# A change to a kernel

A Trainium2 kernel in raw Bass. Each change is traced through the code before it is run; then its result is given, and at the end why.

## The inputs

From the reference program:

~~~python
kernel_name = 'mk_gnn_preln_d1_gnn_r8_6d8190'
_drawn_inputs = setup_inputs
def setup_inputs(seed: int=0):
    np.random.seed(seed)
    _w = jnp.asarray
    def _rec_inputs():
        import jax
        import jax.numpy as jnp
        _gk = jax.random.key(seed)
        x = -0.0006008 + 1.001 * jax.random.normal(jax.random.fold_in(_gk, 1), (6250, 256), jnp.float32)
        _s = jax.random.randint(jax.random.fold_in(_gk, 2), (50000,), 0, 6250, jnp.int32)
        _d = jax.random.randint(jax.random.fold_in(_gk, 3), (50000,), 0, 6250, jnp.int32)
        _loop = jnp.arange(6250, dtype=jnp.int32)
        src = jnp.concatenate([_s, _d, _loop])
        dst = jnp.concatenate([_d, _s, _loop])
        _o = jnp.argsort(dst, stable=True)
        src = src[_o]
        dst = dst[_o]
        edge_attr_256 = -0.000128692 + 0.999872 * jax.random.normal(jax.random.fold_in(_gk, 12), (106250, 256), jnp.float32)
        return (x, src, dst, edge_attr_256)
    x, src, dst, edge_attr_256 = _rec_inputs()
    def _L0_gnn_setup():
        import jax, jax.numpy as jnp
        import numpy as np
        N_NODES = 1250
        N_EDGES = 20000
        D_IN = 256
        D_EDGE = 256
        D_HID = 256
        D_OUT = 256
        key = jax.random.key(seed)
        ks = jax.random.split(key, 12)
        s = 1.0 / np.sqrt(D_IN)
        se = 1.0 / np.sqrt(D_EDGE)
        sh = 1.0 / np.sqrt(D_HID)
        return {'nfeat': jax.random.normal(ks[0], (N_NODES, D_IN), dtype=jnp.float32), 'efeat': jax.random.normal(ks[1], (N_EDGES, D_EDGE), dtype=jnp.float32), 'src': jax.random.randint(ks[2], (N_EDGES,), 0, N_NODES, dtype=jnp.int32), 'dst': jax.random.randint(ks[3], (N_EDGES,), 0, N_NODES, dtype=jnp.int32), 'Wq': jax.random.uniform(ks[4], (D_IN, D_HID), jnp.float32, -s, s), 'bq': jax.random.uniform(ks[5], (D_HID,), jnp.float32, -s, s), 'Wk': jax.random.uniform(ks[6], (D_IN, D_HID), jnp.float32, -s, s), 'bk': jax.random.uniform(ks[7], (D_HID,), jnp.float32, -s, s), 'We': jax.random.uniform(ks[8], (D_EDGE, D_HID), jnp.float32, -se, se), 'be': jax.random.uniform(ks[9], (D_HID,), jnp.float32, -se, se), 'Wr': jax.random.uniform(ks[10], (D_HID, D_OUT), jnp.float32, -sh, sh), 'br': jax.random.uniform(ks[11], (D_OUT,), jnp.float32, -sh, sh)}
    _L0_gnn_all = _L0_gnn_setup()
    _L0_gnn_in = {k: v for k, v in _L0_gnn_all.items() if k in ('Wq', 'bq', 'Wk', 'bk', 'We', 'be', 'Wr', 'br')}
    del _L0_gnn_all
    return {'x': x, 'src': src, 'dst': dst, 'edge_attr_256': edge_attr_256, 'L0_gnn_Wq': _L0_gnn_in['Wq'], 'L0_gnn_bq': _L0_gnn_in['bq'], 'L0_gnn_Wk': _L0_gnn_in['Wk'], 'L0_gnn_bk': _L0_gnn_in['bk'], 'L0_gnn_We': _L0_gnn_in['We'], 'L0_gnn_be': _L0_gnn_in['be'], 'L0_gnn_Wr': _L0_gnn_in['Wr'], 'L0_gnn_br': _L0_gnn_in['br']}
def setup_inputs(seed=0):
    import zlib
    import numpy as np
    out = dict(_drawn_inputs(seed))
    spreads = {}
    factors = {'L0_gnn_br': 6.673}
    for name, (base, spread) in spreads.items():
        noise = np.random.default_rng([zlib.crc32(name.encode()), seed]).standard_normal(out[name].shape)
        drawn = base * np.exp(spread * noise) if base else spread * noise
        out[name] = jnp.asarray(drawn.astype(out[name].dtype))
    for name, factor in factors.items():
        out[name] = (out[name] * factor).astype(out[name].dtype)
    return out
~~~

## The kernel

This version passes the check below. Parts that the changes do not touch are left out, as marked.

~~~python
import numpy as np
import concourse.bass as bass
from concourse import mybir
from contextlib import ExitStack
LANES = 128
NODES = 6250
EDGES = 106250
D = 256
HALVES = D // LANES
BLOCKS = 52
ROWS = BLOCKS * LANES
TILES = 4
GROUP = TILES * LANES
GROUPS = -(-EDGES // GROUP)
UNROLL = 4
BODIES = GROUPS // UNROLL
CHUNKS = 2
GPART = GROUPS // CHUNKS
WIN = 48
PASSES = -(-NODES // WIN)
NO_NODE = -1
EPS = 1e-5
NODE_BLOCKS = 50
NODE_PAIRS = NODE_BLOCKS // 2
FIRST_PAIRS = 2
PAIR_ORDER = tuple(range(FIRST_PAIRS, NODE_PAIRS)) + tuple(range(FIRST_PAIRS))
BLOCK_ORDER = tuple(2 * v + i for v in PAIR_ORDER for i in range(2))
EDGE_PAIRS = TILES // 2
ALL_PAIRS = NODE_PAIRS + EDGE_PAIRS
ALL_BLOCKS = 2 * ALL_PAIRS
NORM_PARTS = ((0, 4), (4, 8), (8, 16), (16, 28), (28, 40), (40, NODE_BLOCKS), (NODE_BLOCKS, ALL_BLOCKS))
# ... lines 32 to 36 left out
Q_SPAN = 2 * LANES - WIN
CLEAR_AHEAD = 2
CLEAR_BODIES = NODE_BLOCKS - CLEAR_AHEAD
BR_LO = 32
# ... lines 41 to 46 left out
LEAD = 2
WARM_TURNS = 40
WARM_BETWEEN = 8
# ... lines 50 to 57 stand in the diff
OUT_SPAN = (OUT_LAG - 2) * LANES
LAST_TILES = -(-EDGES // LANES) - (GROUPS - 1) * TILES
assert 0 < LAST_TILES < TILES and (PASSES - 1) * WIN >= (OUT_BODIES + 1) * LANES
assert Q_SPAN + WIN <= CLEAR_AHEAD * LANES and CLEAR_BODIES < STATIC_BODIES and PASSES * WIN <= NODE_BLOCKS * LANES
assert BODIES % 2 == 0 and Q_BODIES % 2 == 0 and BLOCKS == BODIES and (PASSES - 1) * WIN >= OUT_BODIES * LANES and len(TAIL) < NRING
assert NODE_BLOCKS * LANES >= PASSES * WIN and Q_BODIES + 2 < STATIC_BODIES
assert STATS_AHEAD + sum(STATS_OF_PAIR) == NODE_BLOCKS
assert EMPTY_BLOCK == NODE_BLOCKS - 1 and EMPTY_BLOCK % 2 == 1 and EMPTY_STEP < NODE_PAIRS - 1
assert GROUPS % UNROLL == 0 and GROUPS % CHUNKS == 0 and PASSES * WIN <= ROWS
def gnn_program(nc, x, dst_groups, dst_lanes, src_lanes, edges, Wq, bq, Wk, bk, We, be, Wr, br, out):
# ... lines 68 to 74 left out
    x_blocks = x.rearrange("(b p) d -> b p d", p=LANES)
# ... lines 76 to 79 left out
    with ctx:
# ... lines 81 to 87 left out
        window_cols = sb("window_cols", [LANES, PASSES * WIN], I16)
        lane_wrap = sb("lane_wrap", [2 * WIN, 1], F32)
        nought = sb("nought", [LANES, 1], F32)
        lane_node = sb("lane_node", [2 * WIN, PASSES], F32)
        lane_raw = lane_node
        lane_id = sb("lane_id", [2 * WIN, 1], F32)
        src_idx = sb("src_idx", [LANES, GROUPS, TILES], I32)
        dst_idx = sb("dst_idx", [LANES, GROUPS, TILES], I32)
        rel_idx = sb("rel_idx", [LANES, GROUPS, TILES], F32)
        rel_g = sb("rel_g", [GPART, CHUNKS, GROUP], I16)
        top_g = sb("top_g", [GPART, CHUNKS], F32)
        low_g = sb("low_g", [GPART, CHUNKS], F32)
        win_g = sb("win_g", [GPART, CHUNKS], F32)
# ... lines 101 to 104 left out
        before = sb("before", [LANES, 1], F32)
        table_of = sb("table_of", [LANES, 1], F32)
        in_order = sb("in_order", [LANES, 1], F32)
        narrow = sb("narrow", [LANES, 1], F32)
# ... lines 109 to 119 left out
        br_rows = sb("br_rows", [LANES, D], F32R)
        br_high = sb("br_high", [BR_LO + 1, D], F32R)
# ... lines 122 to 137 left out
        idx = sb("idx", [LANES, 4, TILES], I32)
        q_win = sb("q_win", [2 * WIN + 2, 4, D], F32R)
        rel_row = sb("rel_row", [2 * WIN, 4, GROUP], I16)
        pick = sb("pick", [2 * WIN + 2, 2, GROUP], F32R)
        send = sb("send", [LANES, 2, TILES, WIN], F32R)
        pre = sb("pre", [LANES, 2, TILES * D], F32)
        m_hi = sb("m_hi", [LANES, 2, TILES * D], F32R)
        m_lo = sb("m_lo", [LANES, 2, TILES * D], F32R)
        x_edge = edge[:, UNROLL - 1].rearrange("p h e -> p (h e)").rearrange("p (t d) -> p t d", d=D)
        x_all = ft[:].rearrange("p h r -> p (h r)").rearrange("p (b d) -> p b d", d=D)
        out_x = pre[:, 0].rearrange("p (s d) -> p s d", d=D)
        result = pre[:, 1].rearrange("p (s d) -> p s d", d=D)
        k_out = k_rows[:, 0:2].rearrange("p s t d -> p (s t d)").rearrange("p (v n) -> p v n", n=2 * D)
        q_parts = m_hi[:].rearrange("p s (b d) -> p b s d", d=D)
        dst_g = pre[0:GPART, 0, :].bitcast(I32).rearrange("p (c e) -> p c e", c=CHUNKS)
        w_raw = k_rows[:, 2].rearrange("p t d -> p (t d)").rearrange("p (h n) -> p h n", h=HALVES)
        we_raw = k_rows[:, 3, 0:HALVES]
        wr_raw = k_rows[:, 3, HALVES:2 * HALVES]
        sum_rows = sb("sum_rows", [LANES, 2, D], F32)
        bias_raw = sb("bias_raw", [1, 3, D], F32)
        br_raw = sum_rows[:, 0, :]
        xq, hq = hn[:, 0, :], hn[:, 1, :]
        q_next = hn[:, 2:4, :].bitcast(F32R)
        def pair_ring(own, more):
            own = own[:].rearrange("p (a b) d -> p a (b d)", a=2)
            more = more.rearrange("p (a n) -> p a n", a=2)
            return (own[:, 0], own[:, 1], more[:, 0], more[:, 1])
        pair_hi, pair_lo = pair_ring(hT_hi, m_lo[:, 0]), pair_ring(hT_lo, m_lo[:, 1])
        body_base, ahead = win_f, spans
        gap = rel_g[0:2 * WIN, 0, :]
# ... lines 168 to 179 left out
        s_brload = sem("output_bias_loaded")
# ... lines 181 to 183 left out
        s_rel = sem("rel_stored")
        s_prep = sem("prep_step")
# ... lines 186 to 194 left out
        s_blank = sem("bias_operands_blank")
# ... lines 196 to 198 left out
        s_bhi = sem("bias_hi_ready")
        s_blo = sem("bias_lo_ready")
# ... lines 201 to 213 left out
        s_hT = sem("h_transposed")
# ... lines 215 to 232 left out
        s_edge = [sem(f"edge_loaded_{u}") for u in range(UNROLL)]
        s_row = [sem(f"rel_row_loaded_{u}") for u in range(UNROLL)]
        s_win = [sem(f"q_window_loaded_{u}") for u in range(UNROLL)]
        s_rows = [sem(f"k_rows_gathered_{u}") for u in range(UNROLL)]
# ... lines 237 to 239 left out
        s_idx = sem("idx_ready")
# ... lines 241 to 251 left out
        s_part = sem("part_ready")
        s_turn = sem("part_transposed")
        s_ft = sem("ft_added")
        s_xo = sem("out_x_loaded")
        s_xtail = sem("tail_x_loaded")
# ... lines 257 to 262 left out
        s_blank_sums = sem("sum_rows_blank")
        s_nought = sem("nought_ready")
        s_go_sp = sem("sync_may_go_on")
        def after(eng, semaphore, n):
            if isinstance(n, int) and n < 0:
                return
            eng.wait_ge(semaphore, n + 1)
        def k_stored(eng, i):
            if i < 0:
                return
            eng.wait_ge(s_kstore[i % NRING], 16 * (i // NRING + 1 + (1 if i == NODE_PAIRS - 1 else 0)))
        def one_block(blocks, b):
            if isinstance(b, int):
# ... lines 276 to 279 left out
        def visit(it, u):
            body, slot = it + u // UNROLL, u % UNROLL
            return body, slot, body * UNROLL + slot, body // BODIES, body % BODIES
        def window_start(eng, w, ps):
            if isinstance(ps, int) and ps == 0:
                return w
            return nc.s_assert_within(eng.snap(w + ps * WIN), 0, NODE_BLOCKS * LANES - WIN, skip_runtime_bounds_check_because=(
                "either there is one pass, or the window table is all zeros"))
        def passes_of(eng):
            eng.wait_ge(s_tab, 1)
            return eng.value_load(more_passes[0:1, 0:1], min_val=0, max_val=PASSES - 1) * BODIES + BODIES
        def pairs_of_passes(eng):
# ... lines 292 to 297 stand in the diff
        def k_place(i, j):
            if i == NODE_PAIRS - 1 and j == 1:
                return p_turn[:, 1, 0:D]
# ... lines 301 to 305 left out
        def _(sp):
            def load_x(c):
                first, end = NORM_PARTS[c]
                for b0, b1 in ((first + FIRST_Q, min(end + FIRST_Q, NODE_BLOCKS)), (0, end - Q_BODIES)):
                    if b0 < b1:
                        sp.dma_start(x_all[:, b0:b1, :], x_blocks[b0:b1].rearrange("b p d -> p b d"))\
                            .then_inc(s_x[c], 16)
            def load_weight(w_ap, dst, loaded):
                sp.dma_start(dst, w_ap.rearrange("(h p) n -> p h n", p=LANES)).then_inc(loaded, 16)
            for c in range(5):
                load_x(c)
            for n, b_ap in enumerate((bq, bk, be)):
                sp.dma_start(bias_raw[:, n, :], b_ap.rearrange("(a n) -> a n", a=1)).then_inc(s_wload, 16)
            sp.wait_ge(s_blank_sums, 1)
            for row in (0, BR_LO):
                sp.dma_start(br_raw[row:row + 1, :], br.rearrange("(a n) -> a n", a=1)).then_inc(s_brload, 16)
            def store_k(i):
                v = PAIR_ORDER[i]
                if i == EMPTY_STEP:
                    after(sp, s_kcopy, 2 * i + 1)
# ... lines 326 to 337 left out
            def load_edge(it, u):
                body, slot, n, _, gb = visit(it, u)
                after(sp, s_elo, n - 4)
                g = gb * UNROLL + slot
                src = edges[g] if isinstance(g, int) else edges[bass.ds(g, 1)].rearrange("a p h e -> (a p) h e")
                sp.dma_start(edge[:, slot], src).then_inc(s_edge[slot], 16)
            for i in range(NODE_PAIRS):
                if i < NODE_PAIRS - 1:
# ... lines 346 to 350 left out
                if i == 4:
                    sp.dma_start(dst_g[:], dst_groups.rearrange("(p c) e -> p c e", c=CHUNKS)).then_inc(s_dst, 16)
# ... lines 353 to 356 left out
                if i == 8:
                    sp.dma_start(src_idx[:], src_lanes).then_inc(s_src, 16)
                if i == 10:
                    load_edge(0, 0)
                if i == 16:
# ... lines 362 to 382 stand in the diff
                after(sp, s_pick, n - 4)
                g = gb * UNROLL + slot
                sp.dma_start(rel_row[:, slot, :], rel_table[bass.ds(g, 1), :].to_broadcast([2 * WIN, GROUP]))\
                    .then_inc(s_row[slot], 16)
            def load_window(it, u):
                body, slot, n, ps, gb = visit(it, u)
                g = gb * UNROLL + slot
                w = sp.value_load(win_tab[0:1, bass.ds(g, 1)], min_val=0, max_val=NODES - WIN)
                w0 = window_start(sp, w, ps)
                after(sp, s_prod, n - 4)
                for s in range(2):
                    sp.dma_start(q_win[s * WIN:(s + 1) * WIN, slot, :].bitcast(F32),
                                 q_table[s, bass.ds(w0, WIN), :].bitcast(F32)).then_inc(s_win[slot], 16)
            def load_next_x(it):
                source = one_block(x_blocks, it + FIRST_Q)
                after(sp, s_hq, it - 1)
                sp.dma_start(xq, source).then_inc(s_xq, 16)
            def store_next_q(it):
                if isinstance(it, int):
                    target = q_blocks[:, it + FIRST_Q].rearrange("s p d -> p s d")
                else:
                    target = q_blocks[:, bass.ds(it + FIRST_Q, 1)].rearrange("s a p d -> (a p) s d")
# ... lines 405 to 426 stand in the diff
                sp.dma_start(out_x[:, 0, :], source).then_inc(s_xo, 16)
            def store_out(it):
                target = one_block(out_blocks, out_block(it))
                after(sp, s_fin, it)
                sp.dma_start(target, result[:, 0, :]).then_inc(s_out, 16)
            def loads(it):
                if not isinstance(it, int):
                    sp.wait_ge(s_qnext, (it - 2) * 16)
                elif it > 2:
                    sp.wait_ge(s_qnext, (min(it, Q_BODIES + 2) - 2) * 16)
                for u in range(UNROLL):
                    if u == 1 and (not isinstance(it, int) or it > 1):
                        store_next_q(it - 2)
                    load_edge(it, u)
                    load_row(it, u)
                    load_window(it, u)
                    if u == 2 and (not isinstance(it, int) or it < Q_BODIES):
                        load_next_x(it)
                    if u == 3:
                        if not isinstance(it, int) or it > 1:
                            store_out(it - 2)
                        load_out_x(it - 1)
            def later_loads(it):
                for u in range(UNROLL):
                    load_edge(it, u)
                    load_row(it, u)
                    load_window(it, u)
                    if u == 3:
                        store_out(it - 2)
                        load_out_x(it - 1)
# ... lines 457 to 462 stand in the diff
            with sp.Fori(STATIC_BODIES, bodies) as it:
                later_loads(it)
            store_out(bodies - 2)
            load_out_x(bodies - 1)
            store_out(bodies - 1)
            for t, b in enumerate(TAIL):
                sp.wait_ge(s_fin, bodies + t + 1)
                sp.dma_start(out_blocks[b], result[:, 1 + t, :]).then_inc(s_tail, 16)
            sp.wait_ge(s_out, bodies * 16)
            sp.sem_inc(s_go_sp, 1)
            sp.wait_ge(s_tail, 16 * len(TAIL))
        @block.gpsimd
        def _(pool):
# ... lines 476 to 481 left out
            nc.gpsimd.iota(lane_raw[:], pattern=[[WIN, PASSES]], base=0, channel_multiplier=1,
# ... lines 483 to 489 left out
            nc.gpsimd.iota(window_cols[:], pattern=[[1, PASSES * WIN]], base=0, channel_multiplier=0,
                           allow_small_or_imprecise_dtypes=True).then_inc(s_later, 1)
            def mean(part):
# ... lines 493 to 496 left out
                nc.gpsimd.tensor_scalar(m, m, -0.5, None, ALU.mult).then_inc(s_mean, 1)
            def variance(part):
# ... lines 499 to 501 left out
                link(nc.gpsimd.tensor_tensor(d, d, d, ALU.mult))
                link(nc.gpsimd.tensor_scalar(d, d, D / 4.0, None, ALU.mult))
                link(nc.gpsimd.tensor_tensor(v, stats[:, blocks, 2], stats[:, blocks, 5], ALU.add))
                link(nc.gpsimd.tensor_tensor(v, d, v, ALU.add))
                nc.gpsimd.tensor_scalar(v, v, 1.0 / D, EPS, ALU.mult, ALU.add).then_inc(s_var, 1)
            def refine(part):
                d, v, r = (norm_of(a, part) for a in (diff, var, rstd))
                pool.wait_ge(s_var, part + 1)
                pool.wait_ge(s_inv, part + 1)
                link(nc.gpsimd.tensor_tensor(d, r, r, ALU.mult))
                link(nc.gpsimd.tensor_tensor(d, d, v, ALU.mult))
                link(nc.gpsimd.tensor_scalar(d, d, -0.5, 1.5, ALU.mult, ALU.add))
                nc.gpsimd.tensor_tensor(r, r, d, ALU.mult).then_inc(s_rstd, 1)
            def later_constants():
                nc.gpsimd.memset(bias_lanes[:].bitcast(F32), 0.0).then_inc(s_blank, 1)
                nc.gpsimd.memset(br_rows[:].bitcast(F32), 0.0).then_inc(s_blank, 1)
                pool.wait_ge(s_blank, 2)
                for row in (0, BR_LO):
                    nc.gpsimd.memset(bias_lanes[row:row + 1, :].bitcast(F32), 1.0).then_inc(s_blank, 1)
                    pool.wait_ge(s_blank, 3 if row == 0 else 4)
                nc.gpsimd.iota(body_base[:], pattern=[[LANES, BODIES], [0, UNROLL]], base=0, channel_multiplier=0,
                               allow_small_or_imprecise_dtypes=True).then_inc(s_later, 1)
            def pool_centre(i):
                k = 2 * i
                pool.wait_ge(s_mean, max(p for p, f in enumerate(FIRST_PAIR) if f <= i) + 1)
                if i in (POOL_FROM, VECTOR_PAIRS.stop):
                    pool.wait_ge(s_hn0, i)
                after(pool, s_hT, i - 2)
                nc.gpsimd.tensor_scalar(hn[:, k % NRING, :], x_rows(k), at(minus_mean, k), 0.0,
                                        ALU.add, ALU.max).then_inc(s_hn0, 1)
            for part in range(3):
                mean(part)
                if part > 0:
                    refine(part - 1)
                variance(part)
            def gather_x(tiles):
                if tiles[0] == 0:
                    pool.wait_ge(s_src, 16)
                for j in tiles:
                    nc.gpsimd.indirect_dma_start(
                        out=x_edge[:, j, :], out_offset=None, in_=x,
                        in_offset=bass.IndirectOffsetOnAxis(ap=src_idx[:, 0, j:j + 1], axis=0),
                        engine_sem=s_wrote,
                    ).then_inc(s_xedge, 16)
            for i in range(POOL_FROM, NODE_PAIRS):
                if i == 8:
                    refine(2)
# ... lines 549 to 551 left out
                if i == 11:
                    refine(3)
                if i == 13:
                    mean(4)
                if i == 14:
                    variance(4)
# ... lines 558 to 566 stand in the diff
                if i == 21:
                    refine(5)
                if i == 22:
                    pool.wait_ge(s_mean, NODE_PARTS)
                    pool.wait_ge(s_rstd, NODE_PARTS)
                    nc.gpsimd.tensor_tensor(shift[:, 0:NODE_BLOCKS], minus_mean[:, 0:NODE_BLOCKS],
                                            rstd[:, 0:NODE_BLOCKS], ALU.mult).then_inc(s_shift, 1)
# ... lines 574 to 577 left out
            pool_centre(NODE_PAIRS)
            variance(NODE_PARTS)
            for i in range(NODE_PAIRS + 1, ALL_PAIRS):
                pool_centre(i)
            refine(NODE_PARTS)
            for v in range(NODE_PAIRS - NRING, NODE_PAIRS):
# ... lines 584 to 599 stand in the diff
                        engine_sem=s_wrote,
                    ).then_inc(s_rows[slot], 16)
            for u in range(1, UNROLL):
# ... lines 603 to 608 left out
            bodies = passes_of(pool)
            for it in range(1, STATIC_BODIES):
                for u in range(UNROLL):
                    gather(it, u)
            with pool.Fori(STATIC_BODIES, bodies - 1) as it:
                for u in range(UNROLL):
                    gather(it, u)
            for u in range(UNROLL):
                gather(bodies - 1, u, LAST_TILES if u == UNROLL - 1 else TILES)
        @block.scalar
        def _(act):
# ... lines 620 to 626 left out
            nc.scalar.activation(w_hi[:, :, 0:D], w_raw[:, :, 0:D], ACT.Copy).then_inc(s_wsplit, 1)
            def centre(i, j):
                k = 2 * i + j
                act.wait_ge(s_mean, max(p for p, f in enumerate(FIRST_PAIR) if f <= i) + 1)
                after(act, s_hT, i - 2)
                nc.scalar.activation(hn[:, k % NRING, :], x_rows(k), ACT.Relu,
                                     bias=at(minus_mean, k)).then_inc((s_hn0, s_hn1)[j], 1)
            def h_hi(i):
                after(act, s_hT, i)
                after(act, s_kp, i - NRING)
                nc.scalar.activation(pair_hi[i % NRING], p_turn[:, i % 2, :], ACT.Copy).then_inc(s_hhi, 1)
            def copy_k(i):
                act.wait_ge(s_rstd, max(p for p, f in enumerate(FIRST_PAIR) if f <= i) + 1)
                after(act, s_kp, i if i < NODE_PAIRS else i + 1)
                if i < NODE_PAIRS:
                    k_stored(act, i - NRING)
                elif i == NODE_PAIRS:
                    for v in range(NODE_PAIRS - NRING, NODE_PAIRS):
                        k_stored(act, v)
                if i == EMPTY_STEP:
                    nc.scalar.activation(k_out[:, i % NRING, 0:D], p_sum[:, i % 2, 0:D],
                                         ACT.Copy, scale=at(rstd, 2 * i)).then_inc(s_kcopy, 2)
                    return
                for j in range(2):
                    if i == NODE_PAIRS - 1:
                        after(act, s_kp, i + j)
                    target = (k_out[:, i % NRING, j * D:(j + 1) * D] if i < NODE_PAIRS else
                              k_rows[:, 0, 2 * (i - NODE_PAIRS) + j, :])
                    nc.scalar.activation(target, k_place(i, j),
                                         ACT.Copy, scale=at(rstd, 2 * i + j)).then_inc(s_kcopy, 1)
                    if i == NODE_PAIRS - 1:
                        after(act, s_kcopy, 2 * i + j)
                        act.dma_start(k_blocks[2 * PAIR_ORDER[i] + j], k_out[:, i % NRING, j * D:(j + 1) * D])\
                            .then_inc(s_kstore[i % NRING], 16)
            def first_q_high(v):
                after(act, s_qp, v)
                for j in range(2):
                    nc.scalar.activation(q_parts[:, 2 * v + j, 0], p_first[:, v, j], ACT.Copy,
                                         scale=at(rstd, BLOCK_ORDER.index(2 * v + j))).then_inc(s_qhi, 1)
            def copy_idx(it, u):
                _, slot, n, _, gb = visit(it, u)
                nc.scalar.copy(idx[:, slot, :], src_idx[:, bass.ds(gb * UNROLL + slot, 1), :]
                               .rearrange("p a t -> p (a t)")).then_inc(s_idx, 1)
            def edge_high(it, u):
                body, slot, n, _, _ = visit(it, u)
                act.wait_ge(s_edge[slot], 16 * (body + 1))
                after(act, s_prod, n - 2)
                nc.scalar.activation(edge_hi[:, slot % 2], edge[:, slot], ACT.Copy).then_inc(s_ehi, 1)
            for i in range(2):
                for j in range(2):
                    centre(i, j)
            deviation(0)
            for i in range(NODE_PAIRS):
                h_hi(i)
                if i > 1:
                    copy_k(i - 2)
                if i + 2 < POOL_FROM:
                    centre(i + 2, 0)
                if i + 2 < NODE_PAIRS:
                    centre(i + 2, 1)
                if i in ROOT_STEPS:
                    deviation(ROOT_STEPS.index(i))
                if i == 9:
                    act.wait_ge(s_wload, 16 * 4)
                    nc.scalar.activation(w_hi[:, :, D:2 * D], w_raw[:, :, D:2 * D], ACT.Copy).then_inc(s_wsplit, 1)
                if i == 14:
                    act.wait_ge(s_eload, 16 * 2)
                    nc.scalar.activation(we_hi[:], we_raw[:], ACT.Copy).then_inc(s_esplit, 1)
                if i == 19:
                    nc.scalar.activation(wr_hi[:], wr_raw[:], ACT.Copy).then_inc(s_rsplit, 1)
                if i == 20:
# ... lines 698 to 707 stand in the diff
                h_hi(i)
            def make_pick(it, u):
                body, slot, n, ps, _ = visit(it, u)
                act.wait_ge(s_row[slot], 16 * (body + 1))
                after(act, s_pick, n - 1)
                if not isinstance(it, int):
                    act.sem_inc(s_go_act, 1)
                nc.scalar.activation(gap[:], rel_row[:, slot, :], ACT.Abs, scale=-1.0,
                                     bias=lane_node[:, bass.ds(ps, 1)]).then_inc(s_gap, 1)
                after(act, s_gap, n)
                nc.scalar.activation(pick[0:2 * WIN, slot % 2, :], gap[:], ACT.Relu, bias=1.0, scale=-1.0)\
                    .then_inc(s_pick, 1)
# ... lines 720 to 724 left out
            def take_sum(it, u):
# ... lines 726 to 728 left out
                nc.scalar.activation(sum_rows[0:WIN, slot % 2, :], p_sum[0:WIN, 0, 0:D], ACT.Copy)\
                    .then_inc(s_part, 1)
            def ft_high(it):
                block_cols = bass.ds(out_block(it) * LANES, LANES)
                after(act, s_ft, it * UNROLL - 2)
                after(act, s_outp, it - 1)
                if not isinstance(it, int):
                    act.sem_inc(s_go_act, 1)
                nc.scalar.activation(hT_hi[:, 0, :].rearrange("p (h n) -> p h n", h=HALVES),
                                     ft[:, :, block_cols], ACT.Copy).then_inc(s_fhi, 1)
            def next_h(it):
                after(act, s_hqT, it - 1)
                act.wait_ge(s_xq, (it + 1) * 16)
                if not isinstance(it, int):
# ... lines 743 to 745 left out
            def next_h_high(it):
                after(act, s_hqT, it)
                after(act, s_qnp, it - 1)
                nc.scalar.activation(hT_hi[:, 1, :], p_next, ACT.Copy).then_inc(s_hqhi, 1)
            def next_q_high(it):
                after(act, s_qnp, it)
# ... lines 752 to 760 stand in the diff
                        next_h(it)
                    if u == 1 and q:
                        next_h_high(it)
                    if u == 3 and q:
                        next_q_high(it)
                    message_high(it, u)
# ... lines 767 to 788 stand in the diff
                steps(it, q=it < Q_BODIES)
            with act.Fori(STATIC_BODIES, bodies - 1) as it:
                steps(it)
            def tail_high(t):
                b = TAIL[t]
                nc.scalar.activation(hT_hi[:, 1 + t, :].rearrange("p (h n) -> p h n", h=HALVES),
                                     ft[:, :, b * LANES:(b + 1) * LANES], ACT.Copy).then_inc(s_fhi, 1)
            def last_steps(it):
                copy_idx(it, 3)
                edge_high(it, 2)
                message_high(it, 0)
                make_pick(it, 2)
                take_sum(it, -1)
                edge_high(it, 3)
                message_high(it, 1)
                make_pick(it, 3)
# ... lines 805 to 807 left out
                act.wait_ge(s_ft, it * UNROLL)
# ... lines 809 to 814 left out
                act.wait_ge(s_ft, it * UNROLL + UNROLL)
                act.sem_inc(s_go_act, 1)
                for t in range(1, len(TAIL)):
                    tail_high(t)
            last_steps(bodies - 1)
        @block.vector
        def _(dve):
            linked = [0]
            def link(ins):
                linked[0] += 1
                ins.then_inc(s_prep, 1)
                dve.wait_ge(s_prep, linked[0])
            def row_statistics(k):
                for c, (first, end) in enumerate(NORM_PARTS):
                    if k == first:
# ... lines 830 to 839 left out
            def vector_centre(i):
                k = 2 * i
                dve.wait_ge(s_mean, max(p for p, f in enumerate(FIRST_PAIR) if f <= i) + 1)
# ... lines 843 to 845 left out
                after(dve, s_hT, i - 2)
                nc.vector.scalar_tensor_tensor(hn[:, k % NRING, :], x_rows(k), at(minus_mean, k),
                                               nought[:].to_broadcast([LANES, D]), ALU.add, ALU.max).then_inc(s_hn0, 1)
# ... lines 849 to 853 left out
            def first_q_low(v):
                for j in range(2):
                    after(dve, s_qhi, 2 * v + j)
                    nc.vector.scalar_tensor_tensor(q_parts[:, 2 * v + j, 1], p_first[:, v, j],
                                                   at(rstd, BLOCK_ORDER.index(2 * v + j)),
                                                   q_parts[:, 2 * v + j, 0].bitcast(F32), ALU.mult, ALU.subtract)\
                        .then_inc(s_qlo, 1)
            def widest_span():
# ... lines 862 to 865 left out
                link(nc.vector.scalar_tensor_tensor(ahead[:], ranges[:, 0, :], float(NODES - WIN), body_base[:],
                                                    ALU.min, ALU.subtract))
            def order_of_windows():
                link(nc.vector.tensor_reduce(behind[:], ahead[:], axis=AX.X, op=ALU.min))
                link(nc.vector.tensor_reduce(before[:], ahead[:], axis=AX.X, op=ALU.max))
                link(nc.vector.tensor_scalar(in_order[:], behind[:], float(-OUT_SPAN), None, ALU.is_ge))
                link(nc.vector.tensor_scalar(before[:], before[:], float(Q_SPAN), None, ALU.is_le))
                link(nc.vector.tensor_tensor(in_order[:], in_order[:], before[:], ALU.mult))
                link(nc.vector.tensor_scalar(narrow[:], span[:], float(WIN - 1), None, ALU.is_le))
                link(nc.vector.tensor_tensor(narrow[:], narrow[:], in_order[:], ALU.mult))
            def window_starts():
                for starts in (win_f, win_tab):
# ... lines 878 to 895 stand in the diff
                dve.sem_inc(s_tab, 1)
            nc.vector.memset(nought[:], 0.0).then_inc(s_nought, 1)
            nc.vector.memset(sum_rows[:], 0.0).then_inc(s_blank_sums, 1)
            nc.vector.memset(pick[2 * WIN:2 * WIN + 2, :, :].bitcast(F32), 1.0).then_inc(s_pick1, 1)
# ... lines 900 to 908 left out
            for i in range(NODE_PAIRS):
# ... lines 910 to 920 left out
                if i in (16, 17):
                    link(nc.vector.tensor_reduce(low_g[:, i - 16:i - 15], dst_g[:, i - 16].bitcast(U32), axis=AX.X,
# ... lines 923 to 942 left out
                if i == 23:
                    dve.wait_ge(s_bhi, 1)
                    nc.vector.tensor_tensor(bq_lo[:], bias_raw[:, 0, :], bq_hi[:].bitcast(F32), ALU.subtract)\
                        .then_inc(s_blo, 1)
                if i == 20:
                    for k in range(NODE_BLOCKS, ALL_BLOCKS):
# ... lines 949 to 958 stand in the diff
                after(dve, s_ehi, n)
                nc.vector.tensor_tensor(edge_lo[:, slot % 2], edge[:, slot], edge_hi[:, slot % 2].bitcast(F32),
                                        ALU.subtract).then_inc(s_elo, 1)
            def make_send(it, u):
                body, slot, n, ps, gb = visit(it, u)
                after(dve, s_sum, n - 2)
                rel = rel_idx[:, bass.ds(gb * UNROLL + slot, 1), :].rearrange("p a t -> p (a t)")
                nc.vector.tensor_tensor(
                    send[:, slot % 2], rel.unsqueeze(2).to_broadcast([LANES, TILES, WIN]),
                    window_cols[:, bass.ds(ps * WIN, WIN)].unsqueeze(1).to_broadcast([LANES, TILES, WIN]),
                    ALU.is_equal).then_inc(s_send, 1)
            def add_rows(it, u, last=False):
                body, slot, n, _, _ = visit(it, u)
                tiles = LAST_TILES if last and u == UNROLL - 1 else TILES
                cols = slice(0, tiles * D)
                if not (last and u + LEAD >= UNROLL):
                    dve.wait_ge(s_wrote, TILES * (n + LEAD))
                after(dve, s_prod, n)
                if isinstance(n, int) and n == 0:
# ... lines 978 to 990 left out
            def window_of(it, u):
                _, slot, _, ps, gb = visit(it, u)
                w = dve.value_load(win_tab[0:1, bass.ds(gb * UNROLL + slot, 1)], min_val=0, max_val=NODES - WIN)
                return window_start(dve, w, ps)
            def add_sum(it, u, w0):
                _, slot, n, _, _ = visit(it, u)
                after(dve, s_turn, n)
                window = ft[:, :, bass.ds(w0, WIN)]
                turned = p_turn[:, 0, 0:D].rearrange("p (h n) -> p h n", h=HALVES)[:, :, 0:WIN]
                nc.vector.tensor_tensor(window, window, turned, ALU.add).then_inc(s_ft, 1)
            def ft_low(it):
                block_cols = bass.ds(out_block(it) * LANES, LANES)
                after(dve, s_ft, it * UNROLL - 1)
# ... lines 1004 to 1008 left out
            def finish(it):
                after(dve, s_outp, it)
                dve.wait_ge(s_xo, (it + 1) * 16)
                if not (isinstance(it, int) and it == 0):
                    dve.wait_ge(s_out, it * 16)
                nc.vector.tensor_tensor(result[:, 0, :], p_res, out_x[:, 0, :], ALU.add).then_inc(s_fin, 1)
# ... lines 1015 to 1025 left out
            def output_bias_low():
                dve.wait_ge(s_bhi, 3)
                nc.vector.tensor_tensor(br_rows[BR_LO:BR_LO + 1, :], br_raw[BR_LO:BR_LO + 1, :],
                                        br_high[BR_LO:BR_LO + 1, :].bitcast(F32), ALU.subtract).then_inc(s_blo, 1)
            def steps(it, first=False, q=False):
                for u in range(UNROLL):
                    if not (first and u < 3):
                        w0 = window_of(it, u - 3)
                    if u == 3 and isinstance(it, int) and it <= CLEAR_BODIES:
# ... lines 1035 to 1041 left out
                    if not (first and u < 3):
                        add_sum(it, u - 3, w0)
                    edge_low(it, u + 2)
                    message_low(it, u)
                    if u == 0 and isinstance(it, int) and it < CLEAR_BODIES:
# ... lines 1047 to 1052 stand in the diff
                    if u == 3 and q:
                        next_q_low(it)
                    if u == 2:
                        if not first:
# ... lines 1057 to 1060 left out
            for i in range(NODE_PAIRS, ALL_PAIRS):
                h_lo(i)
            dve.wait_ge(s_lanes, 16)
            nc.vector.tensor_tensor(rel_idx[:], dst_idx[:], win_f[:].unsqueeze(2).to_broadcast(
                [LANES, GROUPS, TILES]), ALU.subtract).then_inc(s_prep, 1)
            for u in range(2):
                edge_low(0, u)
            dve.wait_ge(s_hn0, ALL_PAIRS)
            dve.wait_ge(s_hn1, ALL_PAIRS)
            clear(0, CLEAR_AHEAD)
            dve.wait_ge(s_prep, PREP_STEPS + 1)
            bodies = passes_of(dve)
            steps(0, first=True, q=True)
            for it in range(1, STATIC_BODIES):
                steps(it, q=it < Q_BODIES)
            with dve.Fori(STATIC_BODIES, bodies - 1) as it:
                steps(it)
            def tail_low(t):
                b = TAIL[t]
                dve.wait_ge(s_fhi, bodies + t + 1)
# ... lines 1081 to 1084 left out
            def last_steps(it):
# ... lines 1086 to 1112 left out
                for t in range(1, len(TAIL)):
                    tail_low(t)
            last_steps(bodies - 1)
            dve.wait_ge(s_xtail, 16 * len(TAIL))
            for t, b in enumerate(TAIL):
                dve.wait_ge(s_outp, bodies + t + 1)
                nc.vector.tensor_tensor(result[:, 1 + t, :], p_tail[:, t, 0:D], out_x[:, 1 + t, :], ALU.add)\
                    .then_inc(s_fin, 1)
        @block.tensor
        def _(pe):
            def split_product(target, a_hi, a_lo, b_hi, b_lo, start=True, stop=True):
                for h in range(HALVES):
                    for n, (a, b) in enumerate(((a_hi, b_hi), (a_hi, b_lo), (a_lo, b_hi))):
# ... lines 1126 to 1134 left out
            def turn_h(i):
# ... lines 1136 to 1142 left out
                ins.then_inc(s_hT, 1)
            def k_product(i):
# ... lines 1145 to 1147 left out
                for j in range(1 if i == EMPTY_STEP else 2):
                    ins = split_product(k_place(i, j), turned_pair(pair_hi, i, j),
                                        turned_pair(pair_lo, i, j), wk_hi, wk_lo)
                    if i == NODE_PAIRS - 1 and j == 0:
# ... lines 1152 to 1168 left out
            for i in range(NODE_PAIRS):
                k_product(i)
                if i + 2 < NODE_PAIRS:
# ... lines 1172 to 1176 left out
            for i in range(NODE_PAIRS, ALL_PAIRS):
                turn_h(i)
            for i in range(NODE_PAIRS, ALL_PAIRS):
                k_product(i)
            turn_ident(WARM_LAST, p_turn)
            def edge_product(it, u, tiles=TILES):
                body, slot, n, _, _ = visit(it, u)
                if isinstance(n, int) and n < 2:
# ... lines 1185 to 1196 left out
            def turn_part(it, u):
# ... lines 1198 to 1200 left out
                for h in range(HALVES):
                    ins = nc.tensor.transpose(p_turn[:, 0, h * LANES:(h + 1) * LANES],
                                              sum_rows[:, slot % 2, h * LANES:(h + 1) * LANES], ident[:])
                ins.then_inc(s_turn, 1)
            def window_sum(it, u, tiles=TILES):
# ... lines 1206 to 1208 left out
                for j in range(tiles):
                    for m in (m_hi, m_lo):
                        ins = nc.tensor.matmul(p_sum[0:WIN, 0, 0:D], send[:, slot % 2, j, :],
# ... lines 1212 to 1262 left out
            bodies = pairs_of_bodies * 2
            def tail_product(t):
                pe.wait_ge(s_flo, bodies + t + 1)
# ... lines 1266 to 1317 left out
~~~

## The check

Each version is built for the chip and then run in the instruction-level simulator with its race detector on. The run must end, and the outputs must be finite and agree with the reference within bounds. A version can fail by a data race, a semaphore race, a deadlock, NaN or inf, wrong values, a read of memory that it has not written, or a refusal by the build. The simulator fills memory that was never written with NaN and refuses most reads of bytes that still belong to an earlier tile.

## Change 1, to the kernel above

~~~diff
--- before.py
+++ after.py
@@ -50,8 +50,8 @@
 WARM_LAST = 20
 EMPTY_BLOCK = -(-NODES // LANES)
 EMPTY_STEP = PAIR_ORDER.index(EMPTY_BLOCK // 2)
-FIRST_IDX = UNROLL
 STATIC_BODIES = BODIES - 2
+FIRST_IDX = STATIC_BODIES * UNROLL
 OUT_LAG = 6
 OUT_BODIES = BODIES - OUT_LAG
 TAIL = tuple(range(OUT_BODIES, -(-NODES // LANES)))
@@ -292,6 +292,7 @@
             eng.wait_ge(s_tab, 1)
             return eng.value_load(more_passes[0:1, 0:1], min_val=0, max_val=PASSES - 1) * (BODIES // 2) + BODIES // 2
         SPAN_STEPS = 2 * CHUNKS + 10
+        REL_STEPS = SPAN_STEPS + 1 + CHUNKS
         PREP_STEPS = SPAN_STEPS + 4 + CHUNKS + 2
         def out_block(it):
             return (it + OUT_BODIES) % BODIES
@@ -362,21 +363,23 @@
                     sp.wait_ge(s_prep, 2 * CHUNKS)
                     sp.dma_start(range_table[0].rearrange("(p c) -> p c", c=CHUNKS), low_g[:]).then_inc(s_range, 16)
                     sp.dma_start(range_table[1].rearrange("(p c) -> p c", c=CHUNKS), top_g[:]).then_inc(s_range, 16)
-                if i == 17:
+                if i == 19:
                     sp.wait_ge(s_range, 32)
                     sp.dma_start(ranges[:], range_table.unsqueeze(0).to_broadcast([LANES, 2, GROUPS]))\
                         .then_inc(s_ranges, 16)
                 if i == 14:
                     sp.dma_start(dst_idx[:], dst_lanes).then_inc(s_lanes, 16)
-                if i == 19:
+                if i == 18:
                     load_edge(0, 1)
+                if i == 22:
+                    load_edge(0, 2)
                 if i == 21:
                     sp.wait_ge(s_blo, 2)
                     for n, part in enumerate((bq_hi, bq_lo)):
                         sp.dma_start(q_win[2 * WIN + n:2 * WIN + n + 1, :, :].bitcast(F32),
                                      part[:].bitcast(F32).unsqueeze(1).to_broadcast([1, UNROLL, D]))\
                             .then_inc(s_bqrow, 16)
-            sp.wait_ge(s_prep, PREP_STEPS)
+            sp.wait_ge(s_prep, REL_STEPS)
             sp.dma_start(rel_table.rearrange("(p c) e -> p c e", c=CHUNKS), rel_g[:]).then_inc(s_rel, 16)
             def load_row(it, u):
                 body, slot, n, _, gb = visit(it, u)
@@ -405,22 +408,25 @@
                 after(sp, s_qnhi, it)
                 after(sp, s_qnlo, it)
                 sp.dma_start(target.bitcast(F32), q_next.bitcast(F32)).then_inc(s_qnext, 16)
+            bodies = passes_of(sp)
             store_first_q(0)
+            sp.wait_ge(s_hT, ALL_PAIRS)
+            load_next_x(0)
+            sp.wait_ge(s_rel, 16)
+            for u in range(2):
+                load_row(0, u)
             store_first_q(1)
-            sp.wait_ge(s_rel, 16)
-            for u in range(UNROLL):
-                load_row(0, u)
-            bodies = passes_of(sp)
             sp.wait_ge(s_qfirst[0], 16 * 2)
-            for u in range(UNROLL):
+            for u in range(2):
                 load_window(0, u)
-            load_edge(0, 2)
-            sp.wait_ge(s_hT, ALL_PAIRS)
+            load_row(0, 2)
+            load_window(0, 2)
             load_edge(0, 3)
-            load_next_x(0)
-            sp.wait_ge(s_prep, PREP_STEPS)
-            for t, b in enumerate(TAIL):
-                sp.dma_start(out_x[:, 1 + t, :], x_blocks[b]).then_inc(s_xtail, 16)
+            load_row(0, 3)
+            load_window(0, 3)
+            def load_tail_x():
+                for t, b in enumerate(TAIL):
+                    sp.dma_start(out_x[:, 1 + t, :], x_blocks[b]).then_inc(s_xtail, 16)
             def load_out_x(it):
                 source = one_block(x_blocks, out_block(it))
                 after(sp, s_fin, it - 1)
@@ -457,6 +463,7 @@
             sp.wait_ge(s_qfirst[1], 16 * 2)
             for it in range(1, Q_BODIES + 2):
                 loads(it)
+            load_tail_x()
             sp.wait_ge(s_qnext, Q_BODIES * 16)
             for it in range(Q_BODIES + 2, STATIC_BODIES):
                 later_loads(it)
@@ -558,9 +565,9 @@
                     mean(5)
                     variance(5)
                 if i == 15:
+                    refine(4)
                     gather_x(range(2))
                 if i == 16:
-                    refine(4)
                     later_constants()
                 if i == 17:
                     gather_x(range(2, TILES))
@@ -584,16 +591,16 @@
                 k_stored(pool, v)
             def gather(it, u, tiles=TILES):
                 _, slot, n, _, _ = visit(it, u)
-                first = isinstance(n, int) and n < FIRST_IDX
-                if first:
+                fixed = isinstance(n, int)
+                if not fixed:
+                    after(pool, s_idx, n - FIRST_IDX)
+                elif n < UNROLL:
                     pool.wait_ge(s_src, 16)
-                else:
-                    after(pool, s_idx, n - FIRST_IDX)
                 after(pool, s_pre, n - 4)
                 if not isinstance(it, int):
                     pool.sem_inc(s_go, 1)
                 for j in range(tiles):
-                    offsets = src_idx[:, n, j:j + 1] if first else idx[:, slot, j:j + 1]
+                    offsets = src_idx[:, n, j:j + 1] if fixed else idx[:, slot, j:j + 1]
                     nc.gpsimd.indirect_dma_start(
                         out=k_rows[:, slot, j, :], out_offset=None, in_=k_table,
                         in_offset=bass.IndirectOffsetOnAxis(ap=offsets, axis=0),
@@ -698,10 +705,11 @@
                     act.wait_ge(s_bias, 2)
                     nc.scalar.activation(bq_hi[:], bias_raw[:, 0, :], ACT.Copy).then_inc(s_bhi, 1)
             copy_k(NODE_PAIRS - 2)
-            for i in range(NODE_PAIRS, ALL_PAIRS):
+            centre(NODE_PAIRS, 1)
+            copy_k(NODE_PAIRS - 1)
+            for i in range(NODE_PAIRS + 1, ALL_PAIRS):
                 centre(i, 1)
             deviation(NODE_PARTS)
-            copy_k(NODE_PAIRS - 1)
             for v in range(FIRST_PAIRS):
                 first_q_high(v)
             for i in range(NODE_PAIRS, ALL_PAIRS):
@@ -752,9 +760,15 @@
                 if not (isinstance(it, int) and it == 0):
                     act.wait_ge(s_qnext, it * 16)
                 nc.scalar.activation(q_next[:, 0, :], p_next, ACT.Copy).then_inc(s_qnhi, 1)
+            def output_bias_high():
+                act.wait_ge(s_brload, 16 * 2)
+                act.wait_ge(s_blank, 4)
+                nc.scalar.activation(br_rows[0:1, :], br_raw[0:1, :], ACT.Copy).then_inc(s_bhi, 1)
+                nc.scalar.activation(br_high[BR_LO:BR_LO + 1, :], br_raw[BR_LO:BR_LO + 1, :], ACT.Copy)\
+                    .then_inc(s_bhi, 1)
             def steps(it, first=False, q=False):
                 for u in range(UNROLL):
-                    if not first:
+                    if not isinstance(it, int) or it * UNROLL + u + 3 >= FIRST_IDX:
                         copy_idx(it, u + 3)
                     edge_high(it, u + 2)
                     if u == 0 and q:
@@ -767,22 +781,18 @@
                     make_pick(it, u + 2)
                     if not (first and u < 1):
                         take_sum(it, u - 1)
+                    if first and u == 2:
+                        output_bias_high()
                     if u == 1:
                         ft_high(it)
-            edge_high(0, 0)
+            for u in range(2):
+                edge_high(0, u)
+            make_pick(0, 0)
             for i in range(NODE_PAIRS, ALL_PAIRS):
                 copy_k(i)
-            edge_high(0, 1)
-            for u in range(2):
-                make_pick(0, u)
-            act.wait_ge(s_brload, 16 * 2)
-            act.wait_ge(s_blank, 4)
-            nc.scalar.activation(br_rows[0:1, :], br_raw[0:1, :], ACT.Copy).then_inc(s_bhi, 1)
-            nc.scalar.activation(br_high[BR_LO:BR_LO + 1, :], br_raw[BR_LO:BR_LO + 1, :], ACT.Copy).then_inc(s_bhi, 1)
+            make_pick(0, 1)
             act.wait_ge(s_shift, 1)
             act.wait_ge(s_src, 16)
-            for u in range(FIRST_IDX, FIRST_IDX + 3):
-                copy_idx(0, u)
             bodies = passes_of(act)
             steps(0, first=True, q=True)
             for it in range(1, STATIC_BODIES):
@@ -878,18 +888,20 @@
                     nc.vector.scalar_tensor_tensor(starts[:], ranges[:, 0, :], float(NODES - WIN),
                                                    narrow[:].to_broadcast([LANES, GROUPS]),
                                                    ALU.min, ALU.mult).then_inc(s_prep, 1)
-                nc.vector.scalar_tensor_tensor(win_g[:], low_g[:], float(NODES - WIN),
-                                               narrow[0:GPART, :].to_broadcast([GPART, CHUNKS]),
-                                               ALU.min, ALU.mult).then_inc(s_prep, 1)
                 nc.vector.tensor_scalar(more_passes[:], narrow[:], float(1 - PASSES), float(PASSES - 1),
                                         ALU.mult, ALU.add).then_inc(s_prep, 1)
                 nc.vector.tensor_scalar(lane_wrap[:], lane_id[:], float(WIN), float(WIN), ALU.is_ge, ALU.mult)\
                     .then_inc(s_prep, 1)
+            def group_starts():
+                nc.vector.scalar_tensor_tensor(win_g[:], low_g[:], float(NODES - WIN),
+                                               narrow[0:GPART, :].to_broadcast([GPART, CHUNKS]),
+                                               ALU.min, ALU.mult).then_inc(s_prep, 1)
             def group_nodes(c):
-                dve.wait_ge(s_prep, SPAN_STEPS + 5)
+                dve.wait_ge(s_prep, SPAN_STEPS + 1)
                 nc.vector.tensor_tensor(rel_g[:, c, :], dst_g[:, c, :], win_g[:, c:c + 1].to_broadcast([GPART, GROUP]),
                                         ALU.subtract).then_inc(s_prep, 1)
             def window_table():
+                dve.wait_ge(s_prep, PREP_STEPS - 1)
                 nc.vector.tensor_tensor(lane_node[:], lane_raw[:], lane_wrap[:].to_broadcast([2 * WIN, PASSES]),
                                         ALU.subtract).then_inc(s_prep, 1)
                 dve.wait_ge(s_prep, PREP_STEPS)
@@ -949,10 +961,11 @@
                         row_statistics(k)
             widest_span()
             order_of_windows()
+            group_starts()
+            for c in range(CHUNKS):
+                group_nodes(c)
             inverse(NODE_PARTS)
             window_starts()
-            for c in range(CHUNKS):
-                group_nodes(c)
             window_table()
             def edge_low(it, u):
                 body, slot, n, _, _ = visit(it, u)
@@ -1047,6 +1060,7 @@
                         clear(it + CLEAR_AHEAD)
                     if u == 0 and first:
                         dve.wait_ge(s_unused, 1)
+                    if u == 3 and first:
                         output_bias_low()
                     if u == 1 and q:
                         next_h_low(it)
~~~

### Trace

1. The diff, in order.
 - Constants: `FIRST_IDX` goes from 4 to `STATIC_BODIES * UNROLL` = 50*4 = 200. `REL_STEPS` = 14+1+2 = 17 is new; `PREP_STEPS` = 14+4+2+2 = 22 stays.
 - SP loop: the `ranges` load moves from i=17 to 19, `load_edge(0, 1)` to 18, and `load_edge(0, 2)` is added at 22. The wait before the `rel_g` store becomes 17.
 - SP prologue: `passes_of(sp)` goes first, and rows, windows, `load_next_x(0)` and edge 3 are reordered. `load_tail_x` (`out_x`, `s_xtail`) moves after the loop of `loads`.
 - Pool: `refine(4)` moves from i=16 to 15. `gather` reads `src_idx` whenever n is an int.
 - ACT: `copy_k(24)` goes ahead of `centre(26, 1)` and `deviation(NODE_PARTS)`. The `br` split becomes `output_bias_high`, called in `steps(0)` at u=2. Early `copy_idx` calls go. `make_pick(0, 0)` precedes `copy_k(25)`.
 - DVE: `group_starts` and `group_nodes` precede `inverse` and `window_starts`. `output_bias_low` moves from u=0 to u=3 of the first body.

2. Index hand-off: does any gather miss its `copy_idx`? Gathers of n = 4..199 have int n and read `src_idx[:, n, j:j + 1]`; Pool has already waited on `s_src` in the `gather_x` path. The first symbolic gather, n=200, waits `s_idx` >= 1. ACT's condition `it * UNROLL + u + 3 >= FIRST_IDX` first holds at it=49, u=1 (196+1+3=200), which copies n=200 into slot 0. u=2 and u=3 give 201 and 202, and the Fori's first trip at u=0 gives 203. `last_steps` copies its slot 3. Counts and slots agree.

3. `s_prep` numbering. `order_of_windows` ends at `SPAN_STEPS` = 14. `group_starts` makes 15, and `group_nodes` waits `SPAN_STEPS + 1` = 15 and makes 16 and 17. SP's wait of 17 therefore covers both halves of `rel_g`. `window_starts` then adds four: 18, 19, 20, 21. `window_table` waits `PREP_STEPS - 1` = 21, so `lane_wrap` is written; `lane_node` is step 22, waited before `dve.sem_inc(s_tab, 1)`. The count closes.

4. With SP waiting only for 17, is `lane_node` ready for `make_pick(0, 0)`? That call waits `s_row[0]`; `load_row` follows `passes_of(sp)`, which waits `s_tab`, which follows step 22. Closed. `gap` aliases `rel_g`, but `load_row` also follows `sp.wait_ge(s_rel, 16)`, so the store has finished reading it. Closed.

5. `dst_g` aliases `pre[0:104, 0]`, as does `out_x`. The first `load_out_x` now comes in `loads(1)`, after SP's wait for 17, when `group_nodes` has finished reading. Tail loads come later still, and DVE waits `s_xtail` only at its end. Closed.

6. Could the new order hang? SP needs `s_tab`, then `s_qhi`/`s_qlo`, then `s_hT` of 27. ACT reaches `make_pick(0, 0)` only after `centre(26, 1)`, `deviation`, `first_q_high` and `h_hi(26)`, so all of its contribution precedes its wait on `s_row[0]`. `copy_k(24)` needs `k_product(24)`, which PE issues before `turn_h(25)`; no printed line makes that product need `centre(26, 1)`. `refine(4)` one step earlier depends on `ROOT_STEPS` and the place of `inverse(4)`, which are left out. No printed cycle appears.

7. `load_next_x(0)` writes `xq` = `hn[:, 0, :]`, last used for block 52. The wait `sp.wait_ge(s_hT, ALL_PAIRS)` stands directly before it, so the transpose has read that slot. `load_edge(0, 3)` overwrites `x_edge` and also follows that wait. The edge buffers of slots 1 and 2 have no alias in the printed lines.

8. Windows: `load_window(0, u)` follows `s_qfirst[0]`. A narrow body-0 window ends at most at 208+48 = 256, which is node blocks 0 and 1, covered by `store_first_q(0)`. Closed.

9. Output bias. Which bytes hold `br` until it is split? `br_raw = sum_rows[:, 0, :]`, filled by the SP DMAs into rows 0 and 32 under `s_brload`. `sum_rows` is also the destination of `take_sum`:
 `nc.scalar.activation(sum_rows[0:WIN, slot % 2, :], p_sum[0:WIN, 0, 0:D], ACT.Copy)`.
 WIN is 48, so slot 0 covers both row 0 and row 32. Before the change ACT waited `s_brload` and split `br_raw` ahead of `steps(0)`.

10. ACT's `steps(0, first=True)` by hand after the change.
 - u=0: `not (first and u < 1)` is false, so no `take_sum`.
 - u=1: `take_sum(0, 0)`, slot 0, writes `sum_rows[0:48, 0, :]`.
 - u=2: `take_sum(0, 1)`, slot 1, writes the other half; then `output_bias_high()` waits `s_brload` and reads `br_raw` rows 0 and 32.
 - u=3: `take_sum(0, 2)`, slot 0, writes the same rows again.
 The split thus reads group 0's summed messages in place of `br`.

11. Does anything else order the `br` DMA with `take_sum(0, 0)`? The only printed wait on `s_brload` is inside `output_bias_high`, now later on ACT than that write. `s_blank_sums` orders the memset before the DMA, not the DMA before ACT. Later SP DMAs prove nothing: the Trainium skill (DMA: Bandwidth & Descriptors) states that completion is not FIFO per issuing engine and that the completion semaphore is the ordering available. So the DMA's write and ACT's write touch the same bytes with no happens-before between them. Lines 726 to 728 of `take_sum` are left out, but the explicit `s_brload` wait remains only in the moved function among the printed lines.

12. The low half: DVE at u=3 waits `s_bhi` of 3 and reads `br_raw[BR_LO:BR_LO + 1, :]`. ACT, after raising `s_bhi`, goes on to `take_sum(0, 2)`, which writes row 32 of slot 0. The printed waits show nothing by which ACT waits for `s_blo` or for this read, so it is a second candidate unordered pair; the exact place of `make_send(0, 2)` is left out.

13. Could timing rescue the values? If the DMA lands early, ACT overwrites it at u=1 and the split is wrong. `br` is scaled by 6.673 to about ±0.42, so the lost bias would also make the output wrong. That is a consequence at the end of the run; the unordered accesses are met in the first body.

14. Forecast: the recounting of `s_prep`, the index hand-off and the SP reordering hold on the printed lines. The fault is the late `output_bias_high`: the first `take_sum` writes over `br_raw` with no wait on its load. With the race detector on, that unordered DMA-against-ACT write on `sum_rows` (or DVE's late read against `take_sum(0, 2)`) should be reported first. Wrong values rank second and would follow even on a favourable schedule.

Verdict before the run: it fails with a data race (chance of passing: 4 in 100).

### Result

The version failed with a data race.

~~~text
RaceCondition: Single-core race (core 0)
WRITE(sum_rows) without proper synchronization with prior op READ(sum_rows) which is DVE instruction #155, but this WRITE is only synchronized with DVE instructions through #150.
Prior Instruction I-12778 : DVE TensorTensor wait:S[bias_hi_ready]>=3 out=[dt.float32r@br_rows_set+8192:[[256, 1], [1, 256]]] in=[dt.float32@sum_rows_set+16384:[[512, 1], [1, 256]], dt.float32@br_high_set+8192:[[256, 1], [1, 256]]] op=AluOpType.subtract  update:S[bias_lo_ready]++1
Current Instruction I-9090 : ACT Activation wait:S[part_transposed]>=1 out=[dt.float32@sum_rows_set:[[512, 48], [1, 256]]] in=[dt.float32@p_sum_set:[[1024, 48], [1, 256]], 0, 1, 0] func=ActivationFunctionType.Copy  update:S[part_ready]++1
~~~

## Trying a fix

Step 12 names the reported pair: DVE #155, `output_bias_low`, reads row 32 of `sum_rows`; ACT I-9090 is `take_sum(0, 2)`, waiting `s_turn` >= 1 and synchronised only through DVE #150. Step 10's earlier overwrite by `take_sum(0, 0)` needs mending too.

~~~diff
--- before.py
+++ after.py
@@ -782,5 +782,5 @@
                     if not (first and u < 1):
                         take_sum(it, u - 1)
-                    if first and u == 2:
+                    if first and u == 0:
                         output_bias_high()
                     if u == 1:
@@ -1061,5 +1061,4 @@
                     if u == 0 and first:
                         dve.wait_ge(s_unused, 1)
-                    if u == 3 and first:
                         output_bias_low()
                     if u == 1 and q:
~~~

ACT now splits `br_raw` at u=0, before `take_sum(0, 0)`, and DVE reads it at its former place in u=0, ahead of the `add_rows(0, 1)` whose `s_pre` ACT's `message_high(0, 1)` waits for before `take_sum(0, 0)`. DVE waits `s_bhi` of 3 behind ACT's `make_pick(0, 2)`; that call's row load needs nothing later from DVE, so no cycle appears. Hidden faults in the reordered prologue or in later bodies remain the main risk. Chance of passing: 80 in 100.

The patched version passed the check.

The run confirms that the two moves together pass; neither was tested alone, and the patched version was not run on a chip. It cures the fault: ACT's two reads of `br_raw` precede DVE's read through its wait on `s_bhi`, and all three precede slot 0's reuse through waits that lie partly in left-out lines. It gives up the late places at u=2 and u=3, DVE's entirely; calling `output_bias_high` ahead of `steps(0)` again would give up more.

## Why change 1 failed

Bytes that stage an operand may be reused only once its last read is ordered before the write. The race detector enforces this; the Trainium skill's architecture page calls unsynced concurrent access to the same memory a real hazard, so the outputs on a chip could be wrong too (not run). Before the change, ACT split ahead of `steps(0)`, and DVE's subtraction at u=0 preceded the `add_rows(0, 1)` whose `s_pre` ACT waits for before the first `take_sum`.

The trace in hindsight. Step 12 decided it and holds: DVE's late read is unordered with `take_sum(0, 2)`. Step 10 holds too and is a second fault, which the message does not name: the late split reads what the first `take_sum` left. Step 14 ranked another pair first, the `br` DMA against the first `take_sum`; no message names it. Step 11's "Later SP DMAs prove nothing" is false: a completion increment lands only after every earlier write of its DMA engine, and `make_pick(0, 0)` waits for the full count of a row load that SP issued after the `br` DMAs. That load has 96 rows, so it uses all 16 engines. The "no happens-before" that step 11 draws from it therefore does not hold. Step 10's wrong values were not run apart from the race. Steps 6 and 8 rested in part on left-out code; the patched version's pass bears out that the reordered prologue ends with correct values.

To carry over. When a change moves the reads of a staged operand later, list every write to the same bytes that follows the operand's load, and check that each is ordered after the last of those reads, by a wait or an explicit drain, on the same engine too.
